# A change to a kernel

A Trainium2 kernel in raw Bass. Each change is traced through the code before it is run; then its result is given, and at the end why.

## The inputs

From the reference program:

~~~python
kernel_name = 'mk_adaln_ffn_d1_seqx_r4_1ecc4f'
~~~

The reference program's inputs, by name, type and shape:

~~~text
x: float32 [8, 256, 1024]
itok_B_2_6: int32 [8]
L0_cond_W_gate: float32 [2752, 1024]
L0_cond_W_up: float32 [2752, 1024]
L0_cond_W_down: float32 [1024, 2752]
L0_cond_A_gate: float32 [1, 16, 16, 1024]
L0_cond_B_gate: float32 [1, 16, 2752, 16]
L0_cond_A_up: float32 [1, 16, 16, 1024]
L0_cond_B_up: float32 [1, 16, 2752, 16]
L0_cond_A_down: float32 [1, 16, 16, 2752]
L0_cond_B_down: float32 [1, 16, 1024, 16]
L0_ffn_W_gate: float32 [1024, 8]
L0_ffn_b_gate: float32 [8]
L0_ffn_W_e: float32 [8, 1024, 1024]
L0_ffn_b_e: float32 [8, 1024]
~~~

## The kernel

This version passes the check below. Parts that the changes do not touch are left out, as marked.

~~~python
from contextlib import ExitStack
import concourse.bass as bass
from concourse import mybir
F32 = mybir.dt.float32
F32R = mybir.dt.float32r
BF16 = mybir.dt.bfloat16
I32 = mybir.dt.int32
U32 = mybir.dt.uint32
ALU = mybir.AluOpType
ACT = mybir.ActivationFunctionType
AX = mybir.AxisListType
T = 2048
H = 1024
F = 2752
NG = 4
NC = 22
NU = 65
S2 = 43
NE = 8
NB = 39
NBP = 40
RW = 3
XAT = [S2 + 4, S2 + 7, S2 + 10, S2 + 13]
EARLY = {(0, 0): S2 + 3, (0, 1): S2 + 5, (0, 2): S2 + 7, (0, 3): S2 + 9, (0, 4): S2 + 15, (0, 5): S2 + 16,
         (0, 6): S2 + 17, (0, 7): S2 + 18, (1, 0): S2 + 19, (1, 1): S2 + 20, (1, 2): S2 + 21}
class Jobs:
    def __init__(self):
        self.jobs = []
    def add(self, key, fn, *args):
        self.jobs.append((key, len(self.jobs), fn, args))
    def run(self, eng):
        for _, _, fn, args in sorted(self.jobs, key=lambda j: j[:2]):
            fn(eng, *args)
def unit_gate(g, c):
    return g * NU + 2 * c
def unit_up(g, c):
    return g * NU + (2 * c + 1 if c < NC - 1 else 2 * c)
def unit_down(g, h, j):
    return g * NU + S2 + 11 * h + j
# ... lines 40 to 54 left out
def build(nc, xp, xn, wp, agu, bgu, bdn, itok, wgt, wgb, bg, we, be, cst_f, cst_i, ident_d, ut_d, out):
    pieces = piece_list()
    at = {p: i for i, p in enumerate(pieces)}
    LT = [(12 + t, h, t % 2) for h in range(2) for t in range(4)]
    LT_AT = {(q, h): m for m, (q, h, _) in enumerate(LT)}
    NP = len(pieces)
    ctx = ExitStack()
    with ctx:
        def sb(name, shape, dt):
            return ctx.enter_context(nc.sbuf_tensor(name, shape, dt))
        def sem(name):
            return ctx.enter_context(nc.semaphore(name))
        XO, AO = 0, 8192
        BO = AO + 21 * 1024 + 512
        LO = BO + 2 * 512
        LA = 38 * 32 + 96
        RN = LO + 2 * LA
        R = sb("R", [128, RN], F32R)
        ring = sb("ring", [128, RW * 2048], F32R)
        TT = sb("TT", [96, 3, 512], F32R)
        raw = sb("raw", [128, RW, 1024], F32)
        braw = sb("braw", [96, 2, 512], F32)
        araw = sb("araw", [128, 2, 608], F32)
        ybuf = sb("ybuf", [128, 4, 1024], F32)
        sbuf2 = sb("sbuf2", [128, 4, 512], F32)
        ytp = sb("ytp", [128, 1024], F32)
        ident = sb("ident", [128, 128], F32)
        ut = sb("ut", [128, 256], BF16)
        cf = sb("cf", [128, 352], F32)
        ci = sb("ci", [128, 32], F32)
        wg_s = sb("wg_s", [128, 8, 8], F32)
        bg_s = sb("bg_s", [128, 8], F32)
        Lp = sb("Lp", [128, 2, 4, 8], F32)
        Lg = sb("Lg", [128, 16, 8], F32)
        mx = sb("mx", [128, 16, 8], F32)
        mi = sb("mi", [128, 16, 8], U32)
        lorai = sb("lorai", [128, 8], I32)
        loraf = sb("loraf", [128, 8], F32)
        idx_a = sb("idx_a", [128, 8], U32)
        idx_b = sb("idx_b", [128, 8, NC], U32)
        idx_d = sb("idx_d", [128, 8, 2], U32)
        gidx = sb("gidx", [128, NBP], U32)
        sidx = sb("sidx", [128, NBP], U32)
        meta = sb("meta", [128, 128], I32)
        oE = sb("oE", [128, NBP], F32R)
        msk = sb("msk", [128, 16, 8], BF16)
        oh = sb("oh", [128, 2, 16, 8], BF16)
        posi = sb("posi", [128, 3, 32], U32)
        PS = ctx.enter_context(nc.psum_tensor("PS", [128, 8, 512], F32))
        def x_t(part, k):
            return R[:, XO + part * 4096 + k * 512: XO + part * 4096 + (k + 1) * 512]
        def act_t(c, part):
            o = AO + c * 1024 + part * 512
            return R[:, o:o + 512]
        def b_t(slot):
            return R[0:96, BO + slot * 512: BO + (slot + 1) * 512]
        def a_t(b):
            return R[:, LO + b * LA: LO + (b + 1) * LA]
        def ring_t(n, part):
            o = (n % RW) * 2048 + part * 1024
            return ring[:, o:o + 1024]
        def s_w_t(e, k, part):
            o = (e % 2) * 16384 + k * 2048 + part * 1024
            return R[:, o:o + 1024]
# ... lines 119 to 121 left out
        s_init = sem("s_init")
# ... lines 123 to 125 left out
        s_pe = sem("s_pe")
# ... lines 127 to 129 left out
        s_bh, s_bl = sem("s_bh"), sem("s_bl")
        s_ar, s_lh, s_ll = sem("s_ar"), sem("s_lh"), sem("s_ll")
        s_t, s_th, s_tl = sem("s_t"), sem("s_th"), sem("s_tl")
        s_z = sem("s_z")
        s_ya, s_yd = sem("s_ya"), sem("s_yd")
        s_yst = sem("s_yst")
        s_lt, s_lc, s_lg, s_L = sem("s_lt"), sem("s_lc"), sem("s_lg"), sem("s_L")
        s_wb = [sem("s_wb0"), sem("s_wb1")]
        s_lm = sem("s_lm")
        s_x0 = sem("s_x0")
        s_v = sem("s_v")
        s_m = sem("s_m")
        s_rk = sem("s_rk")
        s_oe, s_pos, s_ob = sem("s_oe"), sem("s_pos"), sem("s_ob")
        s_f, s_f0, s_f1 = sem("s_f"), sem("s_f0"), sem("s_f1")
        s_oh, s_pm, s_meta = sem("s_oh"), sem("s_pm"), sem("s_meta")
        s_b0, s_bd, s_bias = sem("s_b0"), sem("s_bd"), sem("s_bias")
        s_gd = [sem(f"s_gd{i}") for i in range(3)]
        s_tp, s_tc, s_tlo = sem("s_tp"), sem("s_tc"), sem("s_tlo")
        s_blk, s_zr, s_sc = sem("s_blk"), sem("s_zr"), sem("s_sc")
        y_d = nc.dram_tensor("y_scratch", (T, H), F32).ap()
        tok1 = cf[:, 0:16]
        io8 = cf[:, 16:24]
        io40 = cf[:, 24:64]
        thr = cf[:, 64:80]
        tri = cf[:, 80:208]
        io128 = cf[:, 208:336]
        dump = cf[:, 336:337]
        ecol = cf[:, 337:338]
        cB = ci[:, 0:22]
        cD = ci[:, 22:24]
        block = ctx.enter_context(nc.Block())
        def logit_unit(o):
            return 2 * (o // 3)
        @block.sync
        def _(sp):
            def load(i):
                kind, a, b = pieces[i]
                if i >= RW:
                    sp.wait_ge(s_lo, i - RW + 1)
                if kind == "x":
                    src = xp[a * 4 + b]
                elif kind == "w":
                    src = wp[b]
                else:
                    src = we[a, b]
                sp.dma_start(raw[:, i % RW, :], src).then_inc(s_raw[i % RW], 16)
            def wb_before(n):
                g, s = divmod(n, 16)
                if s < 2:
                    return "w", g, 55 + s
                return "w", g + 1, logit_unit(4 * (s - 2) + 3) + 7
            def load_wb(n):
                if n >= 2:
                    sp.wait_ge(s_lm, 4 * (n - 1))
                sp.dma_start(ytp[:, (n % 2) * 512:(n % 2) * 512 + 512],
                             wgb[n % 16].partition_broadcast(128)).then_inc(s_wb[n % 2], 16)
            sp.dma_start(raw[:, 0, 0:512], wp[0][:, 0:512]).then_inc(s_w0, 16)
            load(1)
            sp.dma_start(raw[:, 0, 512:1024], wp[0][:, 512:1024]).then_inc(s_raw[0], 16)
            sp.dma_start(lorai[:, :], itok.partition_broadcast(128)).then_inc(s_c, 16)
            sp.dma_start(ci[:, :], cst_i).then_inc(s_c, 16)
            load(2)
            for dst, src in ((ident[:, :], ident_d), (ut[:, :], ut_d), (cf[:, :], cst_f), (wg_s[:, :, :], wgt),
                             (bg_s[:, :], bg.partition_broadcast(128))):
                sp.dma_start(dst, src).then_inc(s_cb, 16)
            wb = {}
            for n in range(48):
                wb.setdefault(at[wb_before(n)], []).append(n)
            for i in range(RW, len(pieces)):
                for n in wb.get(i, ()):
                    load_wb(n)
                load(i)
        pool = Jobs()
        def ioa(ap):
            return bass.IndirectOffsetOnAxis(ap=ap, axis=0)
        def gather_a(e, g):
            if g == 0:
                e.wait_ge(s_idx, 3)
            else:
                e.wait_ge(s_ll, 2 * g)
            for b in range(2):
                e.indirect_dma_start(out=araw[:, b, :], out_offset=None, in_=agu,
                                     in_offset=ioa(idx_a[:, 2 * g + b:2 * g + b + 1])).then_inc(s_ar, 16)
        def gather_b(e, g, i):
            n = g * 26 + i
            if n >= 2:
                e.wait_ge(s_bl, n - 1)
            if i < NC:
                for b in range(2):
                    e.indirect_dma_start(out=braw[:, n % 2, b * 256:(b + 1) * 256], out_offset=None, in_=bgu,
                                         in_offset=ioa(idx_b[0:96, 2 * g + b, i:i + 1])).then_inc(s_braw[n % 2], 16)
            else:
                h, b = divmod(i - NC, 2)
                e.indirect_dma_start(out=braw[:, n % 2, :], out_offset=None, in_=bdn,
                                     in_offset=ioa(idx_d[0:96, 2 * g + b, h:h + 1])).then_inc(s_braw[n % 2], 16)
        def braw_value(n):
            return 16 * sum(2 if m % 26 < NC else 1 for m in range(n % 2, n + 1, 2))
        def b_use(g, i):
            if i < NC:
                return unit_up(g, i)
            return unit_down(g, (i - NC) // 2, 10)
        def store_y(e, g, h, t0, t1):
            e.wait_ge(s_ya, 4 * g + 2 * h + (t1 + 1) // 2)
            e.wait_ge(s_yd, 4 * g + 2 * h + t1 // 2)
            cols = slice(h * 512, (h + 1) * 512)
            e.dma_start(y_d[g * 512 + t0 * 128:g * 512 + t1 * 128, cols].rearrange("(t p) n -> p t n", p=128),
                        ybuf[:, t0:t1, cols]).then_inc(s_yst, 16)
        def copy_x(e, g):
            e.dma_start(out[g * 512:(g + 1) * 512, :], xn[g * 512:(g + 1) * 512, :]).then_inc(s_x0, 16)
            if g == 0:
                e.dma_start(out[T:T + 128, :], xn[0:128, :]).then_inc(s_x0, 16)
        for g in range(NG):
            pool.add(g * NU - 30, gather_a, g)
            for i in range(26):
                n = g * 26 + i
                p2 = n - 2
                pool.add(b_use(p2 // 26, p2 % 26) - 6 if n >= 2 else -20, gather_b, g, i)
            pool.add(g * NU + 10, lambda e, g=g: (e.wait_ge(s_pe, g * NU + 6), copy_x(e, g)))
            pool.add(g * NU + NU - 11, store_y, g, 0, 0, 4)
            if g < NG - 1:
# ... lines 251 to 254 left out
        OB = ring[:, 0:1280].rearrange("p (s t b) -> p s t b", s=2, b=NBP)
        OR = ring[:, 1280:1280 + 4096].rearrange("p (q r) -> p q r", r=128)
        def block_hots(e):
            for s in range(2):
                e.wait_ge(s_pos, s + 1)
                e.tensor_tensor(OB[:, s], OB[:, s], tok1.rearrange("p (t b) -> p t b", b=1)
                                .to_broadcast([128, 16, NBP]), ALU.mult).then_inc(s_ob, 1)
        def gather_y(e, b):
            if b == 0:
                e.wait_ge(s_yst, 16 * (2 * NG + 3))
                e.wait_ge(s_pm, 2)
                e.wait_ge(s_x0, 16 * (NG + 1))
                e.wait_ge(s_lt, 8)
            if b >= 3:
                e.wait_ge(s_tp, b - 2)
            e.indirect_dma_start(out=ybuf[:, b % 3, :], out_offset=None, in_=y_d,
                                 in_offset=ioa(gidx[:, b:b + 1])).then_inc(s_gd[b % 3], 16)
        def y_lo(e, b):
            e.wait_ge(s_tc, b + 1)
            e.tensor_tensor(ring_t(b % 2, 1), ytp[:, :], ring_t(b % 2, 0), ALU.subtract).then_inc(s_tlo, 1)
        def scatter(e, b):
            e.wait_ge(s_zr, b + 1)
            if b:
                e.wait_ge(s_sc, 16 * b)
            e.indirect_dma_start(out=out, out_offset=ioa(sidx[:, b:b + 1]),
                                 in_=sbuf2[:, 2 * (b % 2):2 * (b % 2) + 2, :].rearrange("p a n -> p (a n)"),
                                 in_offset=None, compute_op=ALU.add).then_inc(s_sc, 16)
        act = Jobs()
        dve = Jobs()
        def arrived(e, i):
            e.wait_ge(s_raw[i % RW], 16 * (i // RW + 1))
        def piece_dst(i, part):
            kind, a, b = pieces[i]
            if kind == "x":
                o = XO + part * 4096 + b * 1024
                return R[:, o:o + 1024]
            if kind == "e":
                return s_w_t(a, b, part)
            return ring_t(a * NU + b, part)
        def early_after(e, k):
            j = 8 * e + k - 4
            return unit_down(NG - 1, 1, j) if j >= 0 else unit_up(NG - 1, NC - 1)
        def split_hi(e, i):
            kind, a, b = pieces[i]
            if i == 0:
                e.wait_ge(s_w0, 16)
                e.activation(ring_t(0, 0)[:, 0:512], raw[:, 0, 0:512], ACT.Copy).then_inc(s_w0h, 1)
                return
            if i == 1:
                arrived(e, 1)
                e.activation(piece_dst(1, 0), raw[:, 1, :], ACT.Copy).then_inc(s_w0h, 1)
                arrived(e, 0)
                e.activation(ring_t(0, 0)[:, 512:1024], raw[:, 0, 512:1024], ACT.Copy).then_inc(s_hi, 2)
                return
            arrived(e, i)
            if kind == "w":
                n = a * NU + b
                if n >= RW:
                    e.wait_ge(s_pe, n - RW + 1)
            elif kind == "e":
                e.wait_ge(s_pe, early_after(a, b) + 1)
            elif a > 0:
                e.wait_ge(s_pe, (a - 1) * NU + S2)
            e.activation(piece_dst(i, 0), raw[:, i % RW, :], ACT.Copy).then_inc(s_hi, 1)
        def split_lo(e, i):
            if i == 0:
                e.wait_ge(s_w0h, 1)
                e.tensor_tensor(ring_t(0, 1)[:, 0:512], raw[:, 0, 0:512], ring_t(0, 0)[:, 0:512],
                                ALU.subtract).then_inc(s_w0l, 1)
                return
            if i == 1:
                e.wait_ge(s_w0h, 2)
                e.tensor_tensor(piece_dst(1, 1), raw[:, 1, :], piece_dst(1, 0), ALU.subtract).then_inc(s_w0l, 1)
                e.wait_ge(s_hi, 2)
                e.tensor_tensor(ring_t(0, 1)[:, 512:1024], raw[:, 0, 512:1024], ring_t(0, 0)[:, 512:1024],
                                ALU.subtract).then_inc(s_lo, 2)
                return
            e.wait_ge(s_hi, i + 1)
            e.tensor_tensor(piece_dst(i, 1), raw[:, i % RW, :], piece_dst(i, 0), ALU.subtract).then_inc(s_lo, 1)
        for i, (kind, a, b) in enumerate(pieces):
            if kind == "w":
                key = a * NU + b - RW if (a, b) != (0, 0) else -7
            elif kind == "x":
                key = -6 + i * 0.01 if a == 0 else (a - 1) * NU + XAT[b] - RW - 0.1
            elif (a, b) in EARLY:
                key = (NG - 1) * NU + EARLY[a, b] - RW - 0.1
            else:
                break
            act.add(key + 0.5, split_hi, i)
            dve.add(key + 0.55, split_lo, i)
        def grp(ap, off):
            return ap[:, 0:38 * 32].rearrange("p (q m) -> p q m", m=32)[:, :, off:off + 16]
        def a_hi(e, g):
            e.wait_ge(s_ar, 32 * (g + 1))
            e.wait_ge(s_init, 1)
            if g:
                e.wait_ge(s_pe, unit_down(g - 1, 0, 1) + 1)
            for b in range(2):
                e.activation(grp(a_t(b), 0), araw[:, b, :].rearrange("p (q m) -> p q m", m=16),
                             ACT.Copy).then_inc(s_lh, 1)
        def a_lo(e, g):
            for b in range(2):
                e.wait_ge(s_lh, 2 * g + b + 1)
                e.tensor_tensor(grp(a_t(b), 16), araw[:, b, :].rearrange("p (q m) -> p q m", m=16),
                                grp(a_t(b), 0), ALU.subtract).then_inc(s_ll, 1)
        def b_hi(e, n):
            e.wait_ge(s_braw[n % 2], braw_value(n))
            if n >= 2:
                e.wait_ge(s_pe, b_use((n - 2) // 26, (n - 2) % 26) + 1)
            e.activation(b_t(n % 2), braw[:, n % 2, :], ACT.Copy).then_inc(s_bh, 1)
        def b_lo(e, n):
            e.wait_ge(s_bh, n + 1)
            m = b_t(n % 2)[32:64, :]
            e.tensor_tensor(m, braw[32:64, n % 2, :], m, ALU.subtract).then_inc(s_bl, 1)
        def t_hi(e, g):
            e.wait_ge(s_t, 2 * g + 1)
            for q in range(2):
                for r in range(2):
                    e.activation(TT[32 * r:32 * r + 32, q, :], PS[32 * q:32 * q + 32, 2, :], ACT.Copy,
                                 scale=0.5).then_inc(s_th, 1)
        def t_lo(e, g):
            e.wait_ge(s_th, 6 * g + 4)
            for q in range(2):
                e.scalar_tensor_tensor(out=TT[64:96, q, :], in0=PS[32 * q:32 * q + 32, 2, :], scalar=0.5,
                                       in1=TT[0:32, q, :], op0=ALU.mult, op1=ALU.subtract).then_inc(s_tl, 1)
        def td_hi(e, g):
            e.wait_ge(s_t, 2 * g + 2)
            for r in range(2):
                e.activation(TT[32 * r:32 * r + 32, 2, :], PS[0:32, 4, :], ACT.Copy, scale=0.5).then_inc(s_th, 1)
        def td_lo(e, g):
            e.wait_ge(s_th, 6 * g + 6)
            e.scalar_tensor_tensor(out=TT[64:96, 2, :], in0=PS[0:32, 4, :], scalar=0.5, in1=TT[0:32, 2, :],
                                   op0=ALU.mult, op1=ALU.subtract).then_inc(s_tl, 1)
        def silu(e, g, c):
            n = g * NC + c
            e.wait_ge(s_pe, unit_gate(g, c) + 1)
            if n >= 2:
                e.wait_ge(s_a, n - 1)
            bank = 2 * (c % 2)
            if c < NC - 1:
                e.activation(sbuf2[:, c % 2, :], PS[:, bank, :], ACT.Silu).then_inc(s_silu, 1)
            else:
                e.wait_ge(s_act, n)
                e.activation(sbuf2[0:64, c % 2, :], PS[0:64, bank, :], ACT.Silu).then_inc(s_silu, 1)
                e.activation(sbuf2[0:64, 2, :], PS[64:128, bank, :], ACT.Copy).then_inc(s_u21, 1)
        def gated(e, g, c):
            n = g * NC + c
# ... lines 402 to 404 left out
            if c < NC - 1:
                e.wait_ge(s_pe, unit_up(g, c) + 1)
                e.tensor_tensor(sbuf2[:, 2 + c % 2, :], sbuf2[:, c % 2, :], PS[:, 2 * (c % 2) + 1, :],
                                ALU.mult).then_inc(s_a, 1)
            else:
                e.wait_ge(s_u21, g + 1)
                e.tensor_tensor(sbuf2[0:64, 2 + c % 2, :], sbuf2[0:64, c % 2, :], sbuf2[0:64, 2, :],
                                ALU.mult).then_inc(s_a, 1)
        def act_hi(e, g, c):
            n = g * NC + c
            e.wait_ge(s_a, n + 1)
            p = 128 if c < NC - 1 else 64
            e.activation(act_t(c, 0)[0:p, :], sbuf2[0:p, 2 + c % 2, :], ACT.Copy).then_inc(s_ah, 1)
        def act_lo(e, g, c):
            n = g * NC + c
            e.wait_ge(s_ah, n + 1)
            if c < NC - 1:
                dst, p = act_t(c, 1), 128
            else:
                dst, p = act_t(c, 0)[64:128, :], 64
            e.tensor_tensor(dst, sbuf2[0:p, 2 + c % 2, :], act_t(c, 0)[0:p, :], ALU.subtract).then_inc(s_act, 1)
        def y_out(e, g, h, tt, s):
            if tt < 3:
                e.wait_ge(s_z, g * 6 + h * 3 + tt + 1)
            else:
                e.wait_ge(s_pe, unit_down(g, h, 10) + 1)
            if g and h == 0:
                e.wait_ge(s_yst, 32 * g)
                e.wait_ge(s_lm, 64 * g)
            dst = ybuf[:, tt, h * 512:(h + 1) * 512]
            if s is s_ya:
                e.activation(dst, PS[:, 4 * h + tt, :], ACT.Copy).then_inc(s, 1)
            else:
                e.tensor_copy(dst, PS[:, 4 * h + tt, :]).then_inc(s, 1)
        def lt_copy(e, m):
            q, h, slot = LT[m]
            e.wait_ge(s_lt, m + 1)
            if m >= 2:
                e.wait_ge(s_lg, m - 1)
            e.activation(ytp[:, slot * 512:(slot + 1) * 512], PS[:, slot, :], ACT.Copy).then_inc(s_lc, 1)
        def best(e, q, t, n):
            e.wait_ge(s_L, n)
            for r in range(q, q + t):
                m = e.max(mx[:, r, :], Lg[:, r, :])
            m.then_inc(s_L, 1)
            e.wait_ge(s_L, n + 1)
            for r in range(q, q + t):
                m = e.max_index(mi[:, r, :], mx[:, r, :], Lg[:, r, :])
            m.then_inc(s_L, 1)
        def choice(e, g):
            e.wait_ge(s_L, 4 * (g + 1) if g < NG - 1 else 18)
            ts = slice(4 * g, 4 * g + 4)
            ids = mi[:, ts, 0:2].rearrange("p t (s o) -> p s t o", o=1)
            e.tensor_tensor(oh[:, :, ts, :], io8.rearrange("p (a b e) -> p a b e", a=1, b=1).to_broadcast([128, 2, 4, 8]),
                            ids.to_broadcast([128, 2, 4, 8]), ALU.is_equal).then_inc(s_oe, 1)
            e.wait_ge(s_oe, g + 1)
            e.tensor_tensor(msk[:, ts, :], oh[:, 0, ts, :], oh[:, 1, ts, :], ALU.add).then_inc(s_m, 1)
        def l_step(e, g, o):
# ... lines 463 to 472 left out
            e.tensor_tensor_reduce(out=PS[:, 5 + n % 3, :], in0=ybuf[:, tt, h * 512:(h + 1) * 512],
                                   in1=ytp[:, (s % 2) * 512:(s % 2) * 512 + 512], scale=1.0, scalar=0.0,
                                   op0=ALU.mult, op1=ALU.add, accum_out=Lp[:, h, tt, x:x + 1]).then_inc(s_lm, 1)
        def l_sum(e, g):
            e.wait_ge(s_lm, 64 * (g + 1))
            if g == 0:
                e.wait_ge(s_cb, 80)
            lg = Lg[:, 4 * g:4 * g + 4, :]
            e.tensor_tensor(lg, Lp[:, 0], Lp[:, 1], ALU.add).then_inc(s_L, 1)
            e.wait_ge(s_L, 4 * g + 1)
            e.tensor_tensor(lg, lg, bg_s[:, :].rearrange("p (o b) -> p o b", o=1).to_broadcast([128, 4, 8]),
                            ALU.add).then_inc(s_L, 1)
            best(e, 4 * g, 4, 4 * g + 2)
        def l_add(e, q):
            e.wait_ge(s_lg, LT_AT[q + 1, 1] + 1)
            n = 12 + 3 * ((q - 12) // 2)
            col = 8 * (q % 4)
            e.tensor_tensor(Lg[:, q:q + 2, :],
                            PS[:, 2 + (q - 12) // 2, col:col + 16].rearrange("p (a b) -> p a b", b=8),
                            bg_s[:, :].rearrange("p (o b) -> p o b", o=1).to_broadcast([128, 2, 8]),
                            ALU.add).then_inc(s_L, 1)
            best(e, q, 2, n + 1)
# ... lines 495 to 514 left out
                    (dve if tt % 2 else act).add(unit_down(g, h, 10) + 0.2, y_out, g, h, tt, s_yd if tt % 2 else s_ya)
            if g < NG - 1:
                for o in range(64):
                    dve.add((g + 1) * NU + logit_unit(o) + 0.6, l_step, g, o)
                dve.add((g + 1) * NU + logit_unit(63) + 0.65, l_sum, g)
                dve.add((g + 1) * NU + logit_unit(63) + 0.66, choice, g)
        for q in range(12, 16):
            act.add(unit_down(NG - 1, 1, q - 11) + 0.06, lt_copy, LT_AT[q, 0])
            act.add(unit_down(NG - 1, 1, 10) + 0.2, lt_copy, LT_AT[q, 1])
            if q % 2:
                dve.add(unit_down(NG - 1, 1, 10) + 0.3, l_add, q - 1)
        dve.add(unit_down(NG - 1, 1, 10) + 0.31, choice, NG - 1)
        bias_raw = araw[:, :, :].rearrange("p b n -> p (b n)")[:, 0:1024]
        bias = R[:, 32768:33792]
        def load_bias(e):
            e.wait_ge(s_ll, 2 * NG)
            e.memset(bias_raw, 0.0).then_inc(s_b0, 1)
            e.wait_ge(s_b0, 1)
            e.dma_start(bias_raw[0:8, :], be).then_inc(s_bd, 16)
            e.dma_start(bias_raw[32:40, :], be).then_inc(s_bd, 16)
        def bias_hi(e):
            e.wait_ge(s_bd, 32)
            e.wait_ge(s_pe, NG * NU)
            e.activation(bias, bias_raw, ACT.Copy).then_inc(s_bias, 1)
        def bias_lo(e):
            e.wait_ge(s_bias, 1)
            e.tensor_tensor(bias[32:64, :], bias_raw[32:64, :], bias[32:64, :], ALU.subtract).then_inc(s_bias, 1)
        pool.add(NG * NU - 8, load_bias)
        act.add(NG * NU + 30, bias_hi)
        dve.add(NG * NU + 30, bias_lo)
        def blk_hi(e, b):
            if b == 0:
                e.wait_ge(s_pm, 2)
                e.wait_ge(s_f, 1)
                e.activation(ring_t(0, 0)[:, 0:512], PS[:, 0, :], ACT.Copy).then_inc(s_f0, 1)
                e.wait_ge(s_tp, 1)
                e.activation(ring_t(0, 0)[:, 512:1024], PS[:, 1, :], ACT.Copy).then_inc(s_tc, 1)
                return
            e.wait_ge(s_tp, b + 1)
            if b >= 2:
                e.wait_ge(s_blk, b)
            tp = PS[:, 2 * (b % 2):2 * (b % 2) + 2, :].rearrange("p a n -> p (a n)")
            e.wait_ge(s_tlo, b)
            e.activation(ytp[:, :], tp, ACT.Copy)
            e.activation(ring_t(b % 2, 0), tp, ACT.Copy).then_inc(s_tc, 1)
        def blk_out(e, b):
            e.wait_ge(s_blk, b + 2)
            if b >= 2:
                e.wait_ge(s_sc, 16 * (b - 1))
            z = PS[:, 4 + 2 * (b % 2):6 + 2 * (b % 2), :]
            e.activation(sbuf2[:, 2 * (b % 2):2 * (b % 2) + 2, :], z, ACT.Relu, scale=0.5).then_inc(s_zr, 1)
        def blocks_in_use(e):
            e.wait_ge(s_meta, 1)
            return e.value_load(meta[0:1, 127:128], min_val=32, max_val=NB)
        def when(e, used, b, fn, *args):
            if b < 32:
                fn(*args)
            elif b < NB:
                with e.If(used > b):
                    fn(*args)
        @block.gpsimd
        def _(e):
            e.memset(R[:, LO:RN].bitcast(F32), 0.0).then_inc(s_init, 1)
            pool.run(e)
            block_hots(e)
            used = blocks_in_use(e)
            for b in range(3):
                gather_y(e, b)
            for b in range(NB):
                when(e, used, b + 1, y_lo, e, b + 1)
                when(e, used, b + 3, gather_y, e, b + 3)
                when(e, used, b, scatter, e, b)
            e.wait_ge(s_sc, e.value_load(meta[0:1, 80:81], min_val=16 * 32, max_val=16 * NB))
        @block.scalar
        def _(e):
            act.run(e)
            used = blocks_in_use(e)
            for b in range(NB):
                when(e, used, b, blk_hi, e, b)
                if b:
                    when(e, used, b - 1, blk_out, e, b - 1)
            when(e, used, NB - 1, blk_out, e, NB - 1)
        RT = ytp
        def linker(e, n):
            n = [n]
            def link(ins):
                n[0] += 1
                ins.then_inc(s_v, 1)
                e.wait_ge(s_v, n[0])
            return link
        def adapter_rows(e):
# ... lines 606 to 614 left out
            e.scalar_tensor_tensor(out=idx_d[:, :, :], in0=l3.to_broadcast([128, 8, 2]), scalar=32.0,
                                   in1=cD.rearrange("p (o c) -> p o c", o=1).to_broadcast([128, 8, 2]),
                                   op0=ALU.mult, op1=ALU.add).then_inc(s_idx, 3)
        dve.add(-5.435, adapter_rows)
        @block.vector
        def _(e):
            dve.run(e)
            link = linker(e, 3)
            def bc(ap, shape):
                return ap.to_broadcast(shape)
# ... lines 625 to 646 left out
            for q in range(0, 32, 8):
                if q % 16 == 0:
                    e.tensor_tensor(OB[:, q // 16], bc(io40.rearrange("p (o b) -> p o b", o=1), [128, 16, NBP]),
                                    bc(posi[:, 1, q:q + 16].rearrange("p (t o) -> p t o", o=1), [128, 16, NBP]),
                                    ALU.is_equal).then_inc(s_pos, 1)
                e.tensor_tensor(OR[:, q:q + 8, :], bc(io128.rearrange("p (o r) -> p o r", o=1), [128, 8, 128]),
                                bc(posi[:, 2, q:q + 8].rearrange("p (q o) -> p q o", o=1), [128, 8, 128]),
                                ALU.is_equal).then_inc(s_oh, 1)
            eb = RT[:, 672:712]
            cm2 = RT[:, 0:320].rearrange("p (b e) -> p b e", e=8)
            link(e.tensor_tensor(cm2, bc(io40.rearrange("p (b o) -> p b o", o=1), [128, NBP, 8]),
                                 bc(cb.rearrange("p (o e) -> p o e", o=1), [128, NBP, 8]), ALU.is_ge))
            link(e.tensor_reduce(eb, cm2, AX.X, ALU.add))
            link(e.tensor_scalar(eb, eb, 7.0, None, ALU.min))
            link(e.tensor_copy(meta[:, 80:80 + NBP], eb))
            link(e.tensor_scalar(meta[:, 0:NBP], meta[:, 80:80 + NBP], 1, None, ALU.bitwise_and))
            link(e.tensor_scalar(meta[:, NBP:2 * NBP], eb, 8.0, float(NP - 56), ALU.mult, ALU.add))
            link(e.tensor_scalar(meta[:, 80:81], cb[:, 7:8], 16.0, None, ALU.mult))
            link(e.tensor_copy(meta[:, 127:128], cb[:, 7:8]))
            link(e.tensor_scalar(meta[:, 120:127], cb[:, 0:7], 1.0, None, ALU.add))
            e.tensor_tensor(oE[:, :], eb, ecol.to_broadcast([128, NBP]), ALU.is_equal).then_inc(s_meta, 1)
            e.wait_ge(s_rk, 2)
            pm1, isz = RT[:, 712:752], RT[:, 752:792]
            PM = PS[:, 1, 0:NBP]
            e.tensor_scalar(gidx[:, :], PM, -1.0, 0.0, ALU.add, ALU.max).then_inc(s_pm, 1)
            e.tensor_scalar(pm1, PM, -1.0, None, ALU.add)
            link(e.tensor_scalar(isz, PM, 0.0, dump, ALU.is_equal, ALU.mult))
            e.tensor_tensor(sidx[:, :], pm1, isz, ALU.add).then_inc(s_pm, 1)
            e.wait_ge(s_f0, 1)
            e.tensor_tensor(ring_t(0, 1)[:, 0:512], PS[:, 0, :], ring_t(0, 0)[:, 0:512], ALU.subtract).then_inc(s_f1, 1)
            e.wait_ge(s_tc, 1)
            e.tensor_tensor(ring_t(0, 1)[:, 512:1024], PS[:, 1, :], ring_t(0, 0)[:, 512:1024],
                            ALU.subtract).then_inc(s_tlo, 1)
            for ex in range(1, NE):
                if ex >= 2:
                    e.wait_ge(s_blk, e.value_load(meta[0:1, 118 + ex:119 + ex], min_val=1, max_val=NB + 1))
                for k in range(8):
                    if (ex, k) in EARLY:
# ... lines 685 to 687 left out
                    link(e.tensor_copy(s_w_t(ex, k, 0), raw[:, i % RW, :]))
                    e.tensor_tensor(s_w_t(ex, k, 1), raw[:, i % RW, :], s_w_t(ex, k, 0), ALU.subtract).then_inc(s_lo, 1)
        @block.tensor
        def _(e):
            def mm3(out_, hi, lo, whi, wlo, start, stop=False):
                e.matmul(out_, hi, whi, start=start, stop=False)
                e.matmul(out_, hi, wlo, start=False, stop=False)
                return e.matmul(out_, lo, whi, start=False, stop=stop)
            def lora_in(g):
                e.wait_ge(s_ll, 2 * g + 2)
                for b in range(2):
                    for k in range(8):
                        for part in range(2):
                            m = e.matmul(PS[:, 2, b * 256:(b + 1) * 256], a_t(b)[:, k * 64:k * 64 + 128],
                                         x_t(part, k)[:, b * 256:(b + 1) * 256], start=(k == 0 and part == 0),
                                         stop=(k == 7 and part == 1))
                m.then_inc(s_t, 1)
            def lora_out(g, c, bank, q, last):
                n = g * 26 + c
                e.wait_ge(s_bl, n + 1)
                e.wait_ge(s_tl, 3 * g + 2)
                for b in range(2):
                    o = b * 256 + q * 128
                    m = e.matmul(PS[:, bank, b * 256:(b + 1) * 256], b_t(n % 2)[:, o:o + 128],
                                 TT[:, q, b * 256:(b + 1) * 256], start=False, stop=last and b == 1)
                return m
            def first(g, c, q):
                n = g * NU + 2 * c + q
                bank = 2 * (c % 2) + q
                m0 = g * NC + c
                e.wait_ge(*((s_w0l, 1) if n == 0 else (s_lo, at[("w", g, 2 * c + q)] + 1)))
                if m0 >= 2:
                    if q == 0:
# ... lines 721 to 729 left out
                for k in range(8):
# ... lines 731 to 733 left out
                    elif c == 0 and q == 0 and k % 2 == 0:
                        e.wait_ge(s_lo, at[("x", g, k // 2)] + 1)
                    e.matmul(PS[:, bank, :], w[0][:, sl], x_t(0, k), start=(k == 0), stop=False)
                    e.matmul(PS[:, bank, :], w[0][:, sl], x_t(1, k), start=False, stop=False)
                    e.matmul(PS[:, bank, :], w[1][:, sl], x_t(0, k), start=False, stop=False)
                if c == NC - 1:
                    lora_out(g, c, bank, 0, False)
                    lora_out(g, c, bank, 1, True).then_inc(s_pe, 1)
                elif c == 0:
                    if q == 0:
                        lora_in(g)
                    else:
                        lora_out(g, 0, 0, 0, True).then_inc(s_pe, 1)
                        lora_out(g, 0, 1, 1, True).then_inc(s_pe, 1)
                else:
                    lora_out(g, c, bank, q, True).then_inc(s_pe, 1)
            def lora_down_in(g, c):
                e.wait_ge(s_act, g * NC + c + 1)
                if c == 0 and g:
                    e.wait_ge(s_ya, 4 * g)
                for part in range(2 if c < NC - 1 else 1):
                    for b in range(2):
                        m = e.matmul(PS[:, 4, b * 256:(b + 1) * 256], a_t(b)[:, (16 + c) * 32:(16 + c) * 32 + 128],
                                     act_t(c, part)[:, b * 256:(b + 1) * 256],
                                     start=(c == 0 and part == 0 and b == 0), stop=(c == NC - 1),
                                     skip_group_check=True)
                if c == NC - 1:
                    m.then_inc(s_t, 1)
            def down(g, h, j):
                n = unit_down(g, h, j)
                e.wait_ge(s_lo, at[("w", g, n - g * NU)] + 1)
                e.wait_ge(s_act, g * NC + 2 * j + 2 if h == 0 else g * NC + NC)
                if j == 0 and h == 0:
                    e.wait_ge(s_a, g * NC + NC - 1)
# ... lines 768 to 772 left out
                def part(tt, cc):
                    c = 2 * j + cc
                    o = PS[:, 4 * h + tt, :]
                    ts = slice(tt * 128, (tt + 1) * 128)
                    whi, wlo = (x[:, cc * 512:(cc + 1) * 512] for x in w)
                    if c < NC - 1:
                        return mm3(o, act_t(c, 0)[:, ts], act_t(c, 1)[:, ts], whi, wlo, start=(c == 0))
                    e.matmul(o, act_t(c, 0)[:, ts], whi, start=False, stop=False)
                    return e.matmul(o, act_t(c, 0)[:, ts], wlo, start=False, stop=False)
                if j < 10:
                    for cc in range(2):
                        for tt in range(4):
                            if j == 0 and h == 0 and cc == 0 and tt == 2:
                                e.wait_ge(s_u21, g + 1)
                            m = part(tt, cc)
                    m.then_inc(s_pe, 1)
                    return
                e.wait_ge(s_tl, 3 * g + 3)
                e.wait_ge(s_bl, g * 26 + NC + 2 * h + 2)
                for tt in range(4):
                    if g == NG - 1 and h == 1:
# ... lines 794 to 800 left out
                    e.matmul(PS[:, 4 * h + tt, :], TT[:, 2, tt * 128:(tt + 1) * 128], b_t(nb_ % 2),
                             start=False, stop=True).then_inc(s_z if tt < 3 else s_pe, 1)
            def logit_turn(m):
                q, h, slot = LT[m]
                g, tt = NG - 1, q % 4
                if m == 0:
                    e.wait_ge(s_cb, 80)
                if m >= 2:
                    e.wait_ge(s_lc, m - 1)
                e.wait_ge(s_yd if tt % 2 else s_ya, 4 * g + 2 * h + tt // 2 + 1)
                for k in range(4):
                    i = e.transpose(PS[:, slot, k * 128:(k + 1) * 128],
                                    ybuf[:, tt, h * 512 + k * 128:h * 512 + (k + 1) * 128], ident[:, :])
                i.then_inc(s_lt, 1)
            def logit_sum(m):
                q, h, slot = LT[m]
                e.wait_ge(s_lc, m + 1)
                col = 8 * (q % 4)
                for k in range(4):
                    i = e.matmul(PS[:, 2 + (q - 12) // 2, col:col + 8],
                                 ytp[:, slot * 512 + k * 128:slot * 512 + (k + 1) * 128], wg_s[:, 4 * h + k, :],
                                 start=(k == 0 and h == 0 and q % 2 == 0), stop=(k == 3 and h == 1),
                                 skip_group_check=True)
                i.then_inc(s_lg, 1)
# ... lines 825 to 847 left out
            def keep_warm(n):
                for _ in range(n):
                    e.matmul(PS[:, 5, 0:256], ut[:, 0:128], ut[:, :], start=True, stop=True)
# ... lines 851 to 858 left out
            e.matmul(rk[:, 0:16, :], ut[:, 0:128], msk[:, :, :], start=False, stop=True,
                     skip_group_check=True).then_inc(s_rk, 1)
            keep_warm(50)
            for q in range(32):
# ... lines 863 to 868 left out
            def turn(b):
                e.wait_ge(s_gd[b % 3], 16 * (b // 3 + 1))
                if b >= 2:
                    e.wait_ge(s_tc, b - 1)
                for k in range(8):
                    m = e.transpose(PS[:, 2 * (b % 2) + k // 4, (k % 4) * 128:(k % 4 + 1) * 128],
                                    ybuf[:, b % 3, k * 128:(k + 1) * 128], ident[:, :])
                    if b == 0 and k == 0:
                        m.then_inc(s_blk, 1)
                    if b == 0 and k == 3:
                        m.then_inc(s_f, 1)
                m.then_inc(s_tp, 1)
            used = blocks_in_use(e)
            keep_warm(35)
            turn(0)
            keep_warm(8)
            e.wait_ge(s_bias, 2)
            def one(b):
                side = e.value_load(meta[0:1, b:b + 1], min_val=0, max_val=1)
                ready = e.value_load(meta[0:1, NBP + b:NBP + b + 1], min_val=NP - 56, max_val=NP)
                off = e.snap(side * 16384)
                if b == 0:
                    e.wait_ge(s_f1, 1)
                else:
                    e.wait_ge(s_tc, b + 1)
                    e.wait_ge(s_tlo, b + 1)
                e.wait_ge(s_lo, ready)
                if b >= 2:
                    e.wait_ge(s_zr, b - 1)
                def products(ks):
                    for k in ks:
                        kk = slice(k * 128, (k + 1) * 128)
                        hi, lo = ring_t(b % 2, 0)[:, kk], ring_t(b % 2, 1)[:, kk]
                        for n in range(2):
                            o = PS[:, 4 + 2 * (b % 2) + n, :]
                            w = [R[:, bass.ds(off + (k * 2048 + p * 1024 + n * 512), 512)] for p in range(2)]
                            mm3(o, hi, lo, w[0], w[1], start=(k == 0))
                products(range(4))
                if b < 31:
                    turn(b + 1)
                if b == 0:
                    e.wait_ge(s_tlo, 1)
                products(range(4, 8))
                for n in range(2):
                    m = e.matmul(PS[:, 4 + 2 * (b % 2) + n, :], oE[:, b:b + 1].to_broadcast([128, 128]),
                                 bias[:, n * 512:(n + 1) * 512], start=False, stop=True)
                m.then_inc(s_blk, 1)
            for b in range(NB):
                if b >= 31:
                    when(e, used, b + 1, turn, b + 1)
                when(e, used, b, one, b)
def tables():
    import numpy as np
    p = np.arange(128)
    cf = np.zeros((128, 352), np.float32)
    cf[:, 0:16] = 128 * np.arange(16) + p[:, None] + 1
    cf[:, 16:24] = np.arange(8)
    cf[:, 24:64] = np.arange(40)
    cf[:, 64:80] = 128 * np.arange(16)
    e = np.arange(8)
    cf[:, 80:144] = (e[None, :] <= e[:, None]).reshape(-1)
    cf[:, 144:208] = (e[None, :] < e[:, None]).reshape(-1)
    cf[:, 208:336] = np.arange(128)
    cf[:, 336] = 2049 + p
    cf[:, 337] = np.where(p < 8, p, np.where((p >= 32) & (p < 40), p - 32, -1))
    ci = np.zeros((128, 32), np.float32)
    ci[:, 0:22] = ((p % 16) * 22)[:, None] + np.arange(22)
    ci[:, 22:24] = ((p % 16) * 2)[:, None] + np.arange(2)
    ci[:, 24] = p
    ut = np.concatenate([(p[:, None] < p[None, :]), np.ones((128, 128), bool)], 1)
    return cf, ci, np.eye(128, dtype=np.float32), ut
def kernel(**inputs):
    import ml_dtypes
    import numpy as np
    import concourse.bacc as bacc
    from concourse import mybir as mb
    from concourse.bass_utils import run_bass_kernel_spmd as run
    A = {k: np.asarray(v) for k, v in inputs.items()}
    x = A["x"].reshape(T, H)
    xp = x.reshape(4, 512, 4, 2, 128).transpose(0, 2, 4, 3, 1).reshape(16, 128, 1024)
    def first(w):
        n = w.shape[0] // 128
        return w.reshape(n, 128, 8, 128).transpose(0, 3, 2, 1).reshape(n, 128, 1024)
# ... lines 952 to 972 left out
    cf, ci, ident, ut = tables()
# ... lines 974 to 980 left out
    args = [nc.dram_tensor(f"in_{k}", v.shape, mb.dt.from_np(v.dtype), kind="ExternalInput").ap()
            for k, v in arrays.items()]
    out = nc.dram_tensor("out_0", (T + 128, H), mb.dt.float32, kind="ExternalOutput").ap()
# ... lines 984 to 987 left out
~~~

## The check

Each version is built for the chip and then run in the instruction-level simulator with its race detector on. The run must end, and the outputs must be finite and agree with the reference within bounds. A version can fail by a data race, a semaphore race, a deadlock, NaN or inf, wrong values, a read of memory that it has not written, or a refusal by the build. The simulator fills memory that was never written with NaN and refuses most reads of bytes that still belong to an earlier tile.

## Change 1, to the kernel above

~~~diff
--- before.py
+++ after.py
@@ -73,8 +73,9 @@
         ring = sb("ring", [128, RW * 2048], F32R)
         TT = sb("TT", [96, 3, 512], F32R)
         raw = sb("raw", [128, RW, 1024], F32)
-        braw = sb("braw", [96, 2, 512], F32)
-        araw = sb("araw", [128, 2, 608], F32)
+        AB = sb("AB", [128, 2240], F32)
+        braw = AB[0:96, 0:1024].rearrange("p (a n) -> p a n", a=2)
+        araw = AB[:, 1024:2240].rearrange("p (a n) -> p a n", a=2)
         ybuf = sb("ybuf", [128, 4, 1024], F32)
         sbuf2 = sb("sbuf2", [128, 4, 512], F32)
         ytp = sb("ytp", [128, 1024], F32)
@@ -96,7 +97,6 @@
         gidx = sb("gidx", [128, NBP], U32)
         sidx = sb("sidx", [128, NBP], U32)
         meta = sb("meta", [128, 128], I32)
-        oE = sb("oE", [128, NBP], F32R)
         msk = sb("msk", [128, 16, 8], BF16)
         oh = sb("oh", [128, 2, 16, 8], BF16)
         posi = sb("posi", [128, 3, 32], U32)
@@ -143,7 +143,7 @@
         s_oe, s_pos, s_ob = sem("s_oe"), sem("s_pos"), sem("s_ob")
         s_f, s_f0, s_f1 = sem("s_f"), sem("s_f0"), sem("s_f1")
         s_oh, s_pm, s_meta = sem("s_oh"), sem("s_pm"), sem("s_meta")
-        s_b0, s_bd, s_bias = sem("s_b0"), sem("s_bd"), sem("s_bias")
+        s_bias, s_zc, s_ba = sem("s_bias"), sem("s_zc"), sem("s_ba")
         s_gd = [sem(f"s_gd{i}") for i in range(3)]
         s_tp, s_tc, s_tlo = sem("s_tp"), sem("s_tc"), sem("s_tlo")
         s_blk, s_zr, s_sc = sem("s_blk"), sem("s_zr"), sem("s_sc")
@@ -155,7 +155,6 @@
         tri = cf[:, 80:208]
         io128 = cf[:, 208:336]
         dump = cf[:, 336:337]
-        ecol = cf[:, 337:338]
         cB = ci[:, 0:22]
         cD = ci[:, 22:24]
         block = ctx.enter_context(nc.Block())
@@ -184,6 +183,15 @@
                     sp.wait_ge(s_lm, 4 * (n - 1))
                 sp.dma_start(ytp[:, (n % 2) * 512:(n % 2) * 512 + 512],
                              wgb[n % 16].partition_broadcast(128)).then_inc(s_wb[n % 2], 16)
+            def load_bias(ex):
+                if ex < 2:
+                    sp.wait_ge(s_ll, 2 * NG)
+                    sp.wait_ge(s_bl, 26 * NG)
+                else:
+                    sp.wait_ge(s_meta, 1)
+                    sp.wait_ge(s_ba, sp.value_load(meta[0:1, 118 + ex:119 + ex], min_val=1, max_val=NB + 1))
+                sp.dma_start(AB[:, (ex % 2) * 1024:(ex % 2) * 1024 + 1024],
+                             be[ex].partition_broadcast(128)).then_inc(s_bias, 16)
             sp.dma_start(raw[:, 0, 0:512], wp[0][:, 0:512]).then_inc(s_w0, 16)
             load(1)
             sp.dma_start(raw[:, 0, 512:1024], wp[0][:, 512:1024]).then_inc(s_raw[0], 16)
@@ -199,6 +207,11 @@
             for i in range(RW, len(pieces)):
                 for n in wb.get(i, ()):
                     load_wb(n)
+                if i == at["e", 1, 3]:
+                    load_bias(0)
+                    load_bias(1)
+                if pieces[i][0] == "e" and pieces[i][1] >= 2 and pieces[i][2] == 3:
+                    load_bias(pieces[i][1])
                 load(i)
         pool = Jobs()
         def ioa(ap):
@@ -272,6 +285,13 @@
         def y_lo(e, b):
             e.wait_ge(s_tc, b + 1)
             e.tensor_tensor(ring_t(b % 2, 1), ytp[:, :], ring_t(b % 2, 0), ALU.subtract).then_inc(s_tlo, 1)
+        def add_bias(e, b):
+            side = e.value_load(meta[0:1, b:b + 1], min_val=0, max_val=1)
+            ready = e.value_load(meta[0:1, 80 + b:81 + b], min_val=16, max_val=16 * NE)
+            e.wait_ge(s_zc, b + 1)
+            e.wait_ge(s_bias, ready)
+            z = sbuf2[:, 2 * (b % 2):2 * (b % 2) + 2, :].rearrange("p a n -> p (a n)")
+            e.tensor_tensor(z, z, AB[:, bass.ds(e.snap(side * 1024), 1024)], ALU.add).then_inc(s_ba, 1)
         def scatter(e, b):
             e.wait_ge(s_zr, b + 1)
             if b:
@@ -347,6 +367,7 @@
         def a_hi(e, g):
             e.wait_ge(s_ar, 32 * (g + 1))
             e.wait_ge(s_init, 1)
+            e.wait_ge(s_ba, 1)
             if g:
                 e.wait_ge(s_pe, unit_down(g - 1, 0, 1) + 1)
             for b in range(2):
@@ -524,24 +545,6 @@
             if q % 2:
                 dve.add(unit_down(NG - 1, 1, 10) + 0.3, l_add, q - 1)
         dve.add(unit_down(NG - 1, 1, 10) + 0.31, choice, NG - 1)
-        bias_raw = araw[:, :, :].rearrange("p b n -> p (b n)")[:, 0:1024]
-        bias = R[:, 32768:33792]
-        def load_bias(e):
-            e.wait_ge(s_ll, 2 * NG)
-            e.memset(bias_raw, 0.0).then_inc(s_b0, 1)
-            e.wait_ge(s_b0, 1)
-            e.dma_start(bias_raw[0:8, :], be).then_inc(s_bd, 16)
-            e.dma_start(bias_raw[32:40, :], be).then_inc(s_bd, 16)
-        def bias_hi(e):
-            e.wait_ge(s_bd, 32)
-            e.wait_ge(s_pe, NG * NU)
-            e.activation(bias, bias_raw, ACT.Copy).then_inc(s_bias, 1)
-        def bias_lo(e):
-            e.wait_ge(s_bias, 1)
-            e.tensor_tensor(bias[32:64, :], bias_raw[32:64, :], bias[32:64, :], ALU.subtract).then_inc(s_bias, 1)
-        pool.add(NG * NU - 8, load_bias)
-        act.add(NG * NU + 30, bias_hi)
-        dve.add(NG * NU + 30, bias_lo)
         def blk_hi(e, b):
             if b == 0:
                 e.wait_ge(s_pm, 2)
@@ -562,7 +565,10 @@
             if b >= 2:
                 e.wait_ge(s_sc, 16 * (b - 1))
             z = PS[:, 4 + 2 * (b % 2):6 + 2 * (b % 2), :]
-            e.activation(sbuf2[:, 2 * (b % 2):2 * (b % 2) + 2, :], z, ACT.Relu, scale=0.5).then_inc(s_zr, 1)
+            y = sbuf2[:, 2 * (b % 2):2 * (b % 2) + 2, :]
+            e.activation(y, z, ACT.Copy).then_inc(s_zc, 1)
+            e.wait_ge(s_ba, b + 2)
+            e.activation(y, y, ACT.Relu, scale=0.5).then_inc(s_zr, 1)
         def blocks_in_use(e):
             e.wait_ge(s_meta, 1)
             return e.value_load(meta[0:1, 127:128], min_val=32, max_val=NB)
@@ -574,7 +580,8 @@
                     fn(*args)
         @block.gpsimd
         def _(e):
-            e.memset(R[:, LO:RN].bitcast(F32), 0.0).then_inc(s_init, 1)
+            e.memset(R[:, LO:LO + LA].bitcast(F32), 0.0).then_inc(s_init, 1)
+            e.memset(R[:, LO + LA:RN].bitcast(F32), 0.0).then_inc(s_ba, 1)
             pool.run(e)
             block_hots(e)
             used = blocks_in_use(e)
@@ -583,8 +590,9 @@
             for b in range(NB):
                 when(e, used, b + 1, y_lo, e, b + 1)
                 when(e, used, b + 3, gather_y, e, b + 3)
+                when(e, used, b, add_bias, e, b)
                 when(e, used, b, scatter, e, b)
-            e.wait_ge(s_sc, e.value_load(meta[0:1, 80:81], min_val=16 * 32, max_val=16 * NB))
+            e.wait_ge(s_sc, e.value_load(meta[0:1, 126:127], min_val=16 * 32, max_val=16 * NB))
         @block.scalar
         def _(e):
             act.run(e)
@@ -658,13 +666,13 @@
                                  bc(cb.rearrange("p (o e) -> p o e", o=1), [128, NBP, 8]), ALU.is_ge))
             link(e.tensor_reduce(eb, cm2, AX.X, ALU.add))
             link(e.tensor_scalar(eb, eb, 7.0, None, ALU.min))
-            link(e.tensor_copy(meta[:, 80:80 + NBP], eb))
-            link(e.tensor_scalar(meta[:, 0:NBP], meta[:, 80:80 + NBP], 1, None, ALU.bitwise_and))
+            link(e.tensor_copy(gidx[:, :], eb))
+            link(e.tensor_scalar(meta[:, 0:NBP], gidx[:, :], 1, None, ALU.bitwise_and))
+            link(e.tensor_scalar(meta[:, 80:80 + NBP], eb, 16.0, 16.0, ALU.mult, ALU.add))
             link(e.tensor_scalar(meta[:, NBP:2 * NBP], eb, 8.0, float(NP - 56), ALU.mult, ALU.add))
-            link(e.tensor_scalar(meta[:, 80:81], cb[:, 7:8], 16.0, None, ALU.mult))
+            link(e.tensor_scalar(meta[:, 126:127], cb[:, 7:8], 16.0, None, ALU.mult))
             link(e.tensor_copy(meta[:, 127:128], cb[:, 7:8]))
-            link(e.tensor_scalar(meta[:, 120:127], cb[:, 0:7], 1.0, None, ALU.add))
-            e.tensor_tensor(oE[:, :], eb, ecol.to_broadcast([128, NBP]), ALU.is_equal).then_inc(s_meta, 1)
+            e.tensor_scalar(meta[:, 120:126], cb[:, 0:6], 1.0, None, ALU.add).then_inc(s_meta, 1)
             e.wait_ge(s_rk, 2)
             pm1, isz = RT[:, 712:752], RT[:, 752:792]
             PM = PS[:, 1, 0:NBP]
@@ -882,7 +890,6 @@
             keep_warm(35)
             turn(0)
             keep_warm(8)
-            e.wait_ge(s_bias, 2)
             def one(b):
                 side = e.value_load(meta[0:1, b:b + 1], min_val=0, max_val=1)
                 ready = e.value_load(meta[0:1, NBP + b:NBP + b + 1], min_val=NP - 56, max_val=NP)
@@ -894,7 +901,7 @@
                     e.wait_ge(s_tlo, b + 1)
                 e.wait_ge(s_lo, ready)
                 if b >= 2:
-                    e.wait_ge(s_zr, b - 1)
+                    e.wait_ge(s_zc, b - 1)
                 def products(ks):
                     for k in ks:
                         kk = slice(k * 128, (k + 1) * 128)
@@ -902,17 +909,14 @@
                         for n in range(2):
                             o = PS[:, 4 + 2 * (b % 2) + n, :]
                             w = [R[:, bass.ds(off + (k * 2048 + p * 1024 + n * 512), 512)] for p in range(2)]
-                            mm3(o, hi, lo, w[0], w[1], start=(k == 0))
+                            m = mm3(o, hi, lo, w[0], w[1], start=(k == 0), stop=(k == 7))
+                    return m
                 products(range(4))
                 if b < 31:
                     turn(b + 1)
                 if b == 0:
                     e.wait_ge(s_tlo, 1)
-                products(range(4, 8))
-                for n in range(2):
-                    m = e.matmul(PS[:, 4 + 2 * (b % 2) + n, :], oE[:, b:b + 1].to_broadcast([128, 128]),
-                                 bias[:, n * 512:(n + 1) * 512], start=False, stop=True)
-                m.then_inc(s_blk, 1)
+                products(range(4, 8)).then_inc(s_blk, 1)
             for b in range(NB):
                 if b >= 31:
                     when(e, used, b + 1, turn, b + 1)
@@ -930,7 +934,6 @@
     cf[:, 144:208] = (e[None, :] < e[:, None]).reshape(-1)
     cf[:, 208:336] = np.arange(128)
     cf[:, 336] = 2049 + p
-    cf[:, 337] = np.where(p < 8, p, np.where((p >= 32) & (p < 40), p - 32, -1))
     ci = np.zeros((128, 32), np.float32)
     ci[:, 0:22] = ((p % 16) * 22)[:, None] + np.arange(22)
     ci[:, 22:24] = ((p % 16) * 2)[:, None] + np.arange(2)
~~~

### Trace

1. The diff, hunk by hunk.
 - `braw` and `araw` become views of one `AB` [128, 2240]. `oE` and `ecol` go.
 - `s_b0` and `s_bd` go, `s_zc` and `s_ba` come, and `s_bias` changes meaning.
 - SP gets `load_bias(ex)`: eight broadcasts into `AB` columns 0:1024 (even ex) or 1024:2048 (odd ex), each adding 16 to `s_bias`.
 - Pool gets `add_bias`, in place on `sbuf2`, counting `s_ba`. `a_hi` waits `s_ba` 1.
 - The old memset, two DMAs and split of the bias go.
 - `blk_out` becomes Copy (`s_zc`), wait `s_ba`, Relu (`s_zr`).
 - The init memset is split over `s_init` and `s_ba`. The last Pool wait reads meta column 126.
 - DVE writes meta 80:120 as 16*eb+16, then 126, 127 and 120:126. `gidx` is scratch.
 - PE drops the bias matmul and the `s_bias` wait, and waits `s_zc` instead of `s_zr`.
 - `cf` column 337 is no longer filled.

2. Space and views. Before: 4096 + 4864 = 8960 bytes per partition. After: 2240*4 = 8960, and `oE` frees 160. `braw` is columns 0:1024 on 96 partitions, and `araw` is 1024:2240 = 2 x 608. The views do not overlap. Growth is nil.

3. The split memset. `R[:, LO:LO + LA]` is a_t(0) and `R[:, LO + LA:RN]` is a_t(1). `a_hi` waits `s_init` 1 and `s_ba` 1, so both are zero before the ACT writes. Both memsets precede `pool.run`, so nothing they need is behind them. `s_ba` = 1 after this.

4. Do the bias loads overwrite live `araw` or `braw`? `load_bias(0)` waits `s_ll` 8 and `s_bl` 104. The last `a_lo` brings `s_ll` to 2*4 = 8, and each waits its `s_lh`, so the ACT reads are over too. The last `b_lo` is n=103 and gives 104, after `s_bh` 104. Earlier gathers were waited through `s_ar` and `s_braw`. The slots are free.

5. Can SP hang at that wait? It stands before the load of ("e",1,3). `piece_list` is left out, but the printed loop `for i, (kind, a, b) in enumerate(pieces)` ends at the first e piece outside `EARLY`, and (1,3) is not in `EARLY`. All w and x splits are registered only there, so a working list has them before that piece. `b_lo` of n=103 therefore needs no piece queued behind the wait. This closes.

6. Later experts. `load_bias(ex)` reads `meta[0:1, 118 + ex]`, columns 120 to 125 for ex 2 to 7. DVE writes `meta[:, 120:126]` = cb[0:6]+1. `s_ba` is 1 from the memset plus one per block, so cb[ex-2]+1 means every block of expert ex-2 has been added. The slot may be overwritten. SP stalls before piece 3 of ex, while the blocks of ex-2 need weights and a bias loaded earlier. The DVE loop itself waits `s_blk` on the same column before splitting ex. No cycle appears. An expert with no block still loads, so the count remains uniform.

7. Meta layout: 0:40 side, 40:80 ready for weights, 80:120 ready for bias, 120:126, 126, 127. These are disjoint. Block 0 with eb=0 gives 16; eb=7 gives 128 = 16*NE, within bounds. The `gidx` scratch is read before its later write by `PM`, with `link` waits between. The last meta write raises `s_meta`, after linked predecessors.

8. Block trips. At b=0, ACT Copy after `s_blk` 2 gives `s_zc` 1. Pool waits `s_zc` 1, adds, `s_ba` = 2. ACT waits `s_ba` b+2 = 2, Relu, `s_zr` 1, and scatter waits `s_zr` 1. At b=20: `s_zc` 21, `s_ba` 22, `s_zr` 21. At b=38: 39, 40, 39. `sbuf2` reuse waits `s_sc` 16*(b-1), the scatter of b-2. The Pool order y_lo(b+1), gather_y(b+3), add_bias(b), scatter(b) matches ACT, which runs blk_hi(b+1) before blk_out(b). No cycle.

9. PSUM reuse. PE waits `s_zc` b-1 before block b, so the Copy of block b-2 has read its banks; Relu now reads SBUF. The `add_bias` operands are `sbuf2` and `AB`, both SBUF, which Pool may use. `stop=(k == 7)` ends each group, and the last product carries `s_blk`: 1 from turn(0) plus b+1.

10. Arithmetic. relu(0.5*(z+bias)) equals the old form, with the bias now unrounded fp32. `be[ex]` is a 1024-wide row, since the old code placed `be` on 8 partitions.

11. Now the `s_bias` count. On SP:
`load_bias(0)`
`load_bias(1)`
Both issue `.then_inc(s_bias, 16)`, and no wait stands between them for the first to finish. For ex=1 the two waits are already met. Both DMAs are in flight on one semaphore. Question: can Pool's wait for 16 be met while load 0 is incomplete?

12. Block 0, expert 0: `ready` = 16 and `e.wait_ge(s_bias, ready)`. The Trainium skill, page "DMA: Bandwidth & Descriptors", says that a DMA's 16 increments come from engines finishing independently, that completion is not FIFO per issuing engine, and that two DMAs in flight sharing one semaphore can pass such a wait before the first has landed. For example, 10 from load 0 and 6 from load 1 make 16. Does another wait order load 1 or the rest of load 0 before this? `s_meta` and `s_pm` come from DVE and `s_zc` from ACT, neither of which waits on `s_bias`; SP's `s_raw` loads do not fence the bias DMA before this wait either. Nothing closes it.

13. The first expert 1 block has `ready` = 32. `load_bias(2)` waits for `s_ba` to reach cb[0]+1, and that wait by itself proves no more than that `s_bias` reached 16; the `s_lo` waits of the piece loads in between come before it too.

14. Elsewhere in the printed code, overlapping DMAs either have a semaphore per slot (`s_raw`, `s_wb`, `s_braw`, `s_gd`) or are awaited by their total (`s_cb` 80), and `scatter` waits for its predecessor. `s_bias` is the one stream with a partial wait over overlapping DMAs. `s_ba` is incremented only by Pool, whose own waits on `s_zc` separate the increments.

15. Weighing. Shapes, space, meta values, slot reuse and deadlock checks close. Open is the wait for 16 on `s_bias`, which increments of load 0 or load 1 can meet. Timing would probably have both landed long before block 0, so values should come out right, but the ordering is missing on every schedule. The stale read of `AB` it could permit is a consequence of the same fault; the wait itself is met first. The forecast is a semaphore race at `s_bias`.

Verdict before the run: it fails with a semaphore race (chance of passing: 17 in 100).

### Result

The version was refused by the build.

~~~text
AssertionError: tensor_scalar: the bit-vector op pair op0=bitwise_and, op1=bypass needs in0 and out of the same dtype, got in0 dt.uint32 and out dt.int32 (the compiler back end: "TSP bitVec op cannot do cast, so input/output dtype must match")
  line 987, in kernel: build(nc, *args, out)
  line 627, in build: @block.vector
  line 670, in _: link(e.tensor_scalar(meta[:, 0:NBP], gidx[:, :], 1, None, ALU.bitwise_and))
~~~

## Trying a fix

The message refuses the `bitwise_and` of line 670 because its input is uint32 and its output int32; `bypass` is the absent second operation. The change first copies `eb` into `gidx`, declared U32, and then writes the AND result to `meta`, declared I32. Before the change both operands lay in `meta`. Step 7 checked the life of the `gidx` scratch, not its dtype. The repair can supply an int32 copy of the 40 expert numbers. Columns 80:120 of `meta` can hold it: the next linked instruction overwrites them with 16*eb+16, computed from `eb`, and readers wait for `s_meta`, raised later. This leaves `gidx` alone and needs neither a cast in the AND nor new space. No other printed bit-vector instruction mixes dtypes.

~~~diff
--- before.py
+++ after.py
@@ -667,6 +667,6 @@
             link(e.tensor_reduce(eb, cm2, AX.X, ALU.add))
             link(e.tensor_scalar(eb, eb, 7.0, None, ALU.min))
-            link(e.tensor_copy(gidx[:, :], eb))
-            link(e.tensor_scalar(meta[:, 0:NBP], gidx[:, :], 1, None, ALU.bitwise_and))
+            link(e.tensor_copy(meta[:, 80:80 + NBP], eb))
+            link(e.tensor_scalar(meta[:, 0:NBP], meta[:, 80:80 + NBP], 1, None, ALU.bitwise_and))
             link(e.tensor_scalar(meta[:, 80:80 + NBP], eb, 16.0, 16.0, ALU.mult, ALU.add))
             link(e.tensor_scalar(meta[:, NBP:2 * NBP], eb, 8.0, float(NP - 56), ALU.mult, ALU.add))
~~~

Both AND operands are now int32, and the `link` waits order the copy, the AND and the overwrite of columns 80:120. The link count and the space are unchanged. The build should get past line 670. Steps 11 and 12 still hold: Pool waits for 16 on `s_bias` while two broadcasts may be in flight. That separate fault was hidden by the refusal and will probably show as a semaphore race, so a pass is unlikely. Chance of passing: 12 in 100.

The patched version failed with a semaphore race.

~~~text
SemaphoreRace: Pool (I-26797) waits for semaphore $152 s_bias >= 16, which can be met by SP (I-727) (incremented it to 16) and also by SP (I-730) (incremented it to 32): on hardware the wait may pass after either.
~~~

### A second try, on top of the first

The build now accepts the AND: the first fault is gone, and the one it hid shows, as steps 11 and 12 found. Pool's `add_bias` wait for `s_bias` 16 can be met by SP's I-727, which reaches 16, or by I-730, which reaches 32. These are likely the loads of experts 0 and 1, issued back to back. The repair can order every load after the increments of all earlier ones. A wait for 16*ex in `load_bias` does so for all eight. With a semaphore per half Pool would have to choose one by the runtime `side` or wait on both; the serial wait keeps its single register-valued wait.

~~~diff
--- before.py
+++ after.py
@@ -185,4 +185,6 @@
                              wgb[n % 16].partition_broadcast(128)).then_inc(s_wb[n % 2], 16)
             def load_bias(ex):
+                if ex:
+                    sp.wait_ge(s_bias, 16 * ex)
                 if ex < 2:
                     sp.wait_ge(s_ll, 2 * NG)
~~~

Load ex is issued only at `s_bias` 16*ex, so increments beyond Pool's `ready` are ordered after those it counts. The new wait needs only SP's own earlier DMAs, so it adds no cycle. It also orders two loads into one half when an expert is empty. `s_ba` and `s_zc` alternate through Pool and ACT, and `logit_turn` still orders the old reads of banks 4 to 7. What remains is a hidden fault in left-out lines or the register-addressed `AB` read. Chance of passing: 79 in 100.

The patched version passed the check.

The run confirms the two repairs together: the build accepts the AND, and no race on `s_bias` is reported; the version was not run on a chip. Together the two patches cure both faults. The serial wait gives up the overlap of bias loads, and SP now holds its later piece loads while load 0 lands.

## Why change 1 failed

The build's rule decides the case: a bit-vector `tensor_scalar` cannot cast, so its input and output need one dtype. Before the change the scratch and the result were both in `meta`, which met it.

The later run showed a second rule. An increment that a wait for at least a count did not count is safe when it is ordered after the wait, or after the increments that the wait counted. Two bias loads in flight gave neither; before the change Pool waited on no bias load, and ACT waited for 32, the total of both DMAs.

On a chip. The build refuses this version, so no program exists and nothing reaches a chip.

The trace in hindsight. Step 7 went wrong. It visited the line and said "The `gidx` scratch is read before its later write by `PM`", which checks order only. The declarations `gidx = sb("gidx", [128, NBP], U32)` and `meta = sb("meta", [128, 128], I32)` show the mismatch. The Trainium skill, in its page on DVE scalar operands and raw-bit mode, says that bit-vector mode passes raw bits through the stream converters, which was reason to compare the dtypes.

Step 15 said that shapes and meta values close, without any dtype check. Its forecast of failure was right, but the build refused the version before any race could be found.

Steps 11 and 12 hold. With the dtypes mended, the first try failed with the semaphore race on `s_bias` that they describe, at the wait for 16. The patched version adds `sp.wait_ge(s_bias, 16 * ex)` before each load after the first and passes.

Step 6 concluded too much from `s_ba`: "The slot may be overwritten." Where expert ex-2 has no block, no `add_bias` waited for its load. The same wait covers this case too.

To carry over. When a change redirects a scratch tensor that feeds a bitwise `tensor_scalar`, compare the declared dtypes of the new input and the output, signed against unsigned included, as well as the order of reads and writes. When DMAs share one semaphore and a wait counts only some of them, order each one that it does not count after that wait, or after the increments that the wait counts, as the patch does; or give it a semaphore of its own.
